# A change to a kernel

A Trainium2 kernel in raw Bass. Each change is traced through the code before it is run; then its result is given, and at the end why.

## The inputs

From the reference program:

~~~python
kernel_name = 'mk_conv_preact_d4_conv_nchw512_r2_edd2a7'
~~~

The reference program's inputs, by name, type and shape:

~~~text
x: float32 [8, 256, 32, 32]
L0_conv_in_w: float32 [256, 256]
L0_conv_in_b: float32 [256]
L0_conv_c1_w: float32 [128, 128]
L0_conv_c1_b: float32 [128]
L0_conv_c2_w: float32 [128, 128, 2, 2]
L0_conv_c2_b: float32 [128]
L0_conv_c3_w: float32 [128, 128, 2, 2]
L0_conv_c3_b: float32 [128]
L0_conv_out_w: float32 [256, 128]
L0_conv_out_b: float32 [256]
L0_conv_xw1: float32 [40, 128]
L0_conv_dtw1: float32 [128, 8]
L0_conv_dtb1: float32 [128]
L0_conv_Al1: float32 [128, 16]
L0_conv_Dv1: float32 [128]
L0_conv_g1: float32 [128]
L0_conv_be1: float32 [128]
L0_conv_xw2: float32 [40, 128]
L0_conv_dtw2: float32 [128, 8]
L0_conv_dtb2: float32 [128]
L0_conv_Al2: float32 [128, 16]
L0_conv_Dv2: float32 [128]
L0_conv_g2: float32 [128]
L0_conv_be2: float32 [128]
L0_conv_xw3: float32 [40, 128]
L0_conv_dtw3: float32 [128, 8]
L0_conv_dtb3: float32 [128]
L0_conv_Al3: float32 [128, 16]
L0_conv_Dv3: float32 [128]
L0_conv_g3: float32 [128]
L0_conv_be3: float32 [128]
L1_conv_qkv_w: float32 [768, 256]
L1_conv_qkv_b: float32 [768]
L1_conv_proj_w: float32 [256, 256]
L1_conv_proj_b: float32 [256]
L2_conv_wdw: float32 [4, 64, 1, 3, 3]
L2_conv_bdw: float32 [4, 64]
L2_conv_gdw: float32 [4, 64]
L2_conv_bedw: float32 [4, 64]
L2_conv_mdw: float32 [4, 64]
L2_conv_vdw: float32 [4, 64]
L2_conv_ws: float32 [4, 4, 1, 1]
L2_conv_bs: float32 [4]
L2_conv_gs: float32 [4]
L2_conv_bes: float32 [4]
L2_conv_ms: float32 [4]
L2_conv_vs: float32 [4]
L2_conv_wo: float32 [256, 256, 1, 1]
L2_conv_bo: float32 [256]
L2_conv_go: float32 [256]
L2_conv_beo: float32 [256]
L2_conv_mo: float32 [256]
L2_conv_vo: float32 [256]
L3_conv_w_qkv: float32 [256, 768]
L3_conv_b_qkv: float32 [768]
L3_conv_w_out: float32 [256, 256]
L3_conv_b_out: float32 [256]
L3_conv_gamma1: float32 [256]
L3_conv_beta1: float32 [256]
L3_conv_gamma2: float32 [256]
L3_conv_beta2: float32 [256]
~~~

## The kernel

This version passes the check below. Parts that the changes do not touch are left out, as marked.

~~~python
from contextlib import ExitStack
import concourse.bass as bass
from concourse import mybir
F32 = mybir.dt.float32
F32R = mybir.dt.float32r
ACT = mybir.ActivationFunctionType
ALU = mybir.AluOpType
AX = mybir.AxisListType
P = 128
B, C, HH, WW = 8, 256, 32, 32
L = HH * WW
CT = C // P
N = 512
NC = L // N
HEADS, DH = 8, 32
GH = 4
GROUPS = HEADS // GH
KT = L // P
D_IN, NST, R_DT = 128, 16, 8
DPG = P // NST
SG = D_IN // DPG
L2, L3 = L // 4, L // 16
W3 = L2 + L3
COLS = 2 * L + W3
PASS_AT = (0, L, 2 * L)
PASS_W = (L, L, W3)
# ... lines 27 to 32 left out
PHASES = GROUPS * NC
# ... lines 34 to 37 left out
PHASE_ROWS = sum(HALF_ROWS) // NC
POOL_SUMS = (0, 1, 2, 3, 5, 6)
DVE_SUMS = (0, 1, 2, 3, 4, 5, 6)
SMALL_U = 1.0 / 128
# ... lines 42 to 44 left out
WOFF, WTOT = {}, 0
# ... lines 46 to 58 left out
        self.sem, self.per = sem, per
    def __call__(self, b, k):
        return self.sem, b * self.per + k
def build(nc, x, wpack, vpack, w8, out):
    with ExitStack() as ctx:
        sb = lambda name, shape, dt=F32: ctx.enter_context(nc.sbuf_tensor(name, shape, dt))
        def sig(name, per):
            return Signal(ctx.enter_context(nc.semaphore(name)), per)
        sem = lambda name: ctx.enter_context(nc.semaphore(name))
        xin = sb("xin", [P, CT, L])
        xr = sb("xr", [P, CT, L])
        xg = sb("xg", [P, CT, L])
        W = sb("W", [P, WTOT])
        V = sb("V", [P, VTOT])
        W8 = sb("W8", [R_DT, 3, 2, P])
        Wd = sb("Wd", [P, 3, P])
# ... lines 75 to 90 left out
        mhalf = sb("mhalf", [P, 1])
# ... lines 92 to 101 left out
        PS = ctx.enter_context(nc.psum_tensor("PS", [P, 8, N], F32))
        with ExitStack() as over:
            so = lambda name, shape, dt=F32: over.enter_context(nc.sbuf_tensor(name, shape, dt))
            Brep = so("Brep", [P, COLS])
            Crep = so("Crep", [P, COLS])
            work = so("work", [P, 12, L])
            yv = so("yv", [P, 3, L])
            f1 = so("f1", [P, L])
            f23 = so("f23", [P, W3])
            dstk = so("dstk", [P, 2, COLS], F32R)
            ustk = so("ustk", [P, 2, COLS], F32R)
        with ExitStack() as over:
            so = lambda name, shape, dt=F32: over.enter_context(nc.sbuf_tensor(name, shape, dt))
# ... lines 115 to 121 left out
            mx = so("mx", [P, NC, PHASE_ROWS])
            mboth = so("mboth", [P, PHASE_ROWS])
            nm = so("nm", [PHASE_ROWS, 2, P], F32R)
        with ExitStack() as over:
            so = lambda name, shape, dt=F32: over.enter_context(nc.sbuf_tensor(name, shape, dt))
            br = so("br", [P, 2, L])
# ... lines 128 to 135 stand in the diff
        sq = PT[:, 0, :, :]
        rstd = PT[:, 1, :, :]
        w_in = W[:, WOFF["in_w"]:WOFF["in_w"] + 512].rearrange("p (k m) -> p k m", k=2)
        w_c1 = W[:, WOFF["c1"]:WOFF["c1"] + 128]
        w_c2 = W[:, WOFF["c2"]:WOFF["c2"] + 512].rearrange("p (k m) -> p k m", k=4)
        w_c3 = W[:, WOFF["c3"]:WOFF["c3"] + 512].rearrange("p (k m) -> p k m", k=4)
        w_xb = W[:, WOFF["xb"]:WOFF["xb"] + 384].rearrange("p (s m) -> p s m", s=3)
        w_xc = W[:, WOFF["xc"]:WOFF["xc"] + 384].rearrange("p (s m) -> p s m", s=3)
# ... lines 144 to 151 left out
        prepared = sem("prepared")
# ... lines 153 to 158 left out
        gn_xa, gn_xb = sig("gn_xa", 4), sig("gn_xb", 4)
        xp_ps, xp_sb = sig("xp_ps", 2), sig("xp_sb", 2)
        f1_ps, f1_sb = sig("f1_ps", 2), sig("f1_sb", 2)
        f2_ps, f2_sb = sig("f2_ps", 1), sig("f2_sb", 1)
        f3_ps, f3_sb = sig("f3_ps", 1), sig("f3_sb", 1)
        pre_ps, brep_ps, crep_ps = sig("pre_ps", 3), sig("brep_ps", 3), sig("crep_ps", 3)
# ... lines 165 to 173 stand in the diff
        dA_sb, dBx_sb = sig("dA_sb", 64), sig("dBx_sb", 48)
        scanned, hC_sb, y_ps = sig("scanned", 96), sig("hC_sb", 48), sig("y_ps", 12)
        y_sb = sig("y_sb", 6)
        lm_ps, lm_d, lm_sq, lv_ps = sig("lm_ps", 4), sig("lm_d", 4), sig("lm_sq", 4), sig("lv_ps", 4)
        lv_ln, lv_rs, ln_n = sig("lv_ln", 4), sig("lv_rs", 4), sig("ln_n", 4)
        levels = sig("levels", 10)
        z_ps, z_sb, gated = sig("z_ps", 2), sig("z_sb", 1), sig("gated", 1)
# ... lines 181 to 202 left out
        NPREP = 38
        def norm_job(k):
            return [(L, yv[:, 0, :], xg[:, 1, :], 0, 0), (L, yv[:, 1, :], xg[:, 1, :], 0, 0),
                    (W3, yv[:, 2, 0:W3], work[:, 2, 0:W3], 6, 4),
                    (W3, yv[:, 2, N:N + W3], work[:, 3, 0:W3], 7, 5)][k]
# ... lines 208 to 212 left out
        def _(sp):
# ... lines 214 to 219 left out
            def attention(b, a):
                for g in range(GROUPS):
                    n = 4 * a + 2 * g
                    def queries(j):
                        for blk, part in enumerate((0, 1, 0)):
# ... lines 225 to 230 left out
                    for j in range(GH):
                        for blk, part in enumerate((0, 0, 1)):
# ... lines 233 to 257 left out
        def _(pool):
# ... lines 259 to 268 left out
            step_(pool.affine_select(out=gv, in_=gv, compare_op=ALU.is_ge, fill=0.0, base=0,
                                     pattern=[[-8, 16], [0, 8]], channel_multiplier=1))
            step_(pool.affine_select(out=gv, in_=gv, compare_op=ALU.is_ge, fill=0.0, base=7,
                                     pattern=[[8, 16], [0, 8]], channel_multiplier=-1))
            step_(pool.memset(e8[:, :], 1.0))
            step_(pool.affine_select(out=e8[:, :], in_=e8[:, :], compare_op=ALU.is_ge, fill=0.0, base=0,
                                     pattern=[[-NST, DPG]], channel_multiplier=1))
            step_(pool.affine_select(out=e8[:, :], in_=e8[:, :], compare_op=ALU.is_ge, fill=0.0, base=NST - 1,
# ... lines 277 to 282 left out
                s4 = sel32[:, :, :].rearrange("p g (d n) -> p g d n", n=NST)
                step_(pool.affine_select(out=s4, in_=s4, compare_op=ALU.not_equal, fill=1.0, base=base,
                                         pattern=[[-8, 8], [-1, 8], [0, NST]], channel_multiplier=1))
            step_(pool.memset(mean128[:, :], 1.0 / 128))
            step_(pool.memset(mean256[:, :], 1.0 / 256))
            step_(pool.memset(ones32[:, :], 1.0))
# ... lines 289 to 318 stand in the diff
                        pool.wait_ge(*y_ps(b, (n - 6) // 4 + 1))
                    if n == 0:
# ... lines 321 to 326 stand in the diff
                    else:
                        pool.wait_ge(*scanned(b, 32 + 4 * (n - 32) + 4))
                        two = lambda t: t.rearrange("p (d w) -> p d w", d=2)[:, :, 0:W3]
                        pool.tensor_tensor(two(slot), two(h), Crep[:, None, at:at + W3].broadcast_to((P, 2, W3)),
                                           ALU.mult).then_inc(hC_sb.sem, 1)
                pool.wait_ge(*x_new(b, 4))
                one = ones32[96:98, 0:1].broadcast_to((2, HEADS * L))
                pool.tensor_tensor(KS[96:98, :, :].rearrange("p h n -> p (h n)"), one, one,
                                   ALU.mult).then_inc(ones_in.sem, 1)
                for a in range(2):
# ... lines 337 to 339 left out
                    for ph in range(PHASES - 1):
                        if ph == 2:
                            pool.wait_ge(*pv_ps(b, (PHASES * a + 1) * KT))
                        for k in range(1, len(POOL_SUMS)):
# ... lines 344 to 348 left out
                            pool.tensor_tensor(total, first, PT[:, i % 3, :, :], ALU.add).then_inc(sum_pool.sem, 1)
# ... lines 350 to 353 left out
        def _(act):
# ... lines 355 to 358 left out
            act.activation(Aneg[:, :], v("Al", 0, 3 * SG), ACT.Exp).then_inc(logged, 1)
            act.activation(tmp6, v("bn_v", 0, 6), ACT.Ln, bias=eps[:, :]).then_inc(logged, 1)
            act.wait_ge(logged, 2)
            act.activation(tmp6, tmp6, ACT.Exp, scale=-0.5).then_inc(logged, 1)
            def group_norm(b, s, X):
                act.wait_ge(*gn_gv(b, s + 1))
                act.activation(lnv, PS[:, 6, 0:2], ACT.Ln, scale=4.0 / L, bias=eps[:, :]).then_inc(gn_ln.sem, 1)
                act.wait_ge(*gn_ln(b, s + 1))
                act.activation(rs, lnv, ACT.Exp, scale=-0.5).then_inc(gn_rs.sem, 1)
                act.wait_ge(*gn_rs(b, s + 1))
                act.wait_ge(*gn_sh(b, s + 1))
                act.activation(xg[:, 1, :], X[:, 1, :], ACT.Identity, scale=rs[:, 1:2],
                               bias=sh[:, 1:2]).then_inc(gn_xb.sem, 1)
            def block0(b):
                for c in range(NC):
# ... lines 374 to 430 stand in the diff
                    act.activation(t, ybuf, ACT.Square).then_inc(lm_sq.sem, 1)
                def norm_roots(k):
                    w, ybuf, t, mb, vb = norm_job(k)
                    act.wait_ge(*lv_ps(b, k + 1))
                    src = PS[:, vb:vb + 2, :].rearrange("p a n -> p (a n)")[:, 0:w] if w > N else PS[:, vb, 0:w]
                    act.activation(t, src, ACT.Ln, bias=eps[:, :]).then_inc(lv_ln.sem, 1)
                    act.wait_ge(*lv_ln(b, k + 1))
                    act.activation(t, t, ACT.Exp, scale=-0.5).then_inc(lv_rs.sem, 1)
                act.wait_ge(*rests_in(b, 8))
                act.wait_ge(*rests_pool(b, 4))
                for n in range(3 * SG):
# ... lines 442 to 444 left out
                    dst = src = decay_of(n)
                    if ps < 2:
                        act.activation(dst, src, ACT.Exp, scale=Aneg[:, ps * SG + g:ps * SG + g + 1]).then_inc(dA_sb.sem, 1)
                    else:
                        act.activation(dst[:, 0:L2], src[:, 0:L2], ACT.Exp,
                                       scale=Aneg[:, SG + g:SG + g + 1]).then_inc(dA_sb.sem, 1)
                        act.activation(dst[:, L2:W3], src[:, L2:W3], ACT.Exp,
                                       scale=Aneg[:, 2 * SG + g:2 * SG + g + 1]).then_inc(dA_sb.sem, 1)
# ... lines 453 to 461 left out
            def chan_norm(b, s, X, gamma, beta):
# ... lines 463 to 467 left out
                for c in range(NC):
                    n = NC * s + c
                    act.wait_ge(*cv_ps(b, n + 1))
                    act.activation(rstd[:, c, :], PS[:, 2 + c, :], ACT.Ln, bias=eps[:, :]).then_inc(cv_ln.sem, 1)
                    act.wait_ge(*cv_ln(b, n + 1))
                    act.activation(rstd[:, c, :], rstd[:, c, :], ACT.Exp, scale=-0.5).then_inc(cv_rs.sem, 1)
                for c in range(NC):
                    n = NC * s + c
                    act.wait_ge(*cn_n(b, 2 * n + 2))
                    act.activation(X[:, 1, c * N:c * N + N], X[:, 1, c * N:c * N + N], ACT.Identity,
                                   scale=v(gamma, 1), bias=v(beta, 1)).then_inc(cn_xb.sem, 1)
            def attention(b, a):
                bq = ("qkv_b1", "qkv_b3")[a]
                for g in range(GROUPS):
                    for kind in range(2):
                        n = 2 * g + kind
                        act.wait_ge(*qk_ps(b, 4 * a + n + 1))
                        if g == 1:
                            for done in (stackedq, stackedk)[kind][0]:
                                act.wait_ge(*done(b, (a + 1) * 48))
                        src = PS[:, 2 * kind:2 * kind + 2, :].rearrange("p a n -> p (a n)")
                        act.activation(piece[:, kind, 0, :], src, ACT.Identity,
                                       bias=v(bq, 2 * kind + g)).then_inc(qk_head.sem, 1)
                for q in range(2):
                    act.wait_ge(*v_ps(b, 2 * a + q + 1))
                    act.activation(Vt[:, 4 * q:4 * q + 4, :].rearrange("p k c -> p (k c)"),
                                   PS[:, 2 * q:2 * q + 2, :].rearrange("p a n -> p (a n)"), ACT.Copy).then_inc(v_sb.sem, 1)
                def neg_max(ph):
# ... lines 496 to 499 left out
                    act.activation(nm[:, 0, :], PS[0:PHASE_ROWS, 6, 0:P], ACT.Copy, scale=-1.0).then_inc(nm_head.sem, 1)
                def reciprocals(j):
                    act.wait_ge(*pv_ps(b, (j + 1) * KT))
                    act.activation(lr[:, 0, :], PS[:, 1, :], ACT.Ln).then_inc(den_ln.sem, 1)
# ... lines 504 to 506 left out
                    act.activation(lr[:, 1, :], lr[:, 0, :], ACT.Exp, scale=-1.0).then_inc(den_rc.sem, 1)
                neg_max(0)
                for ph in range(PHASES):
                    for kt in range(KT):
# ... lines 511 to 513 left out
                        if i % (PHASES * KT) >= 3:
                            act.wait_ge(*pv_ps(b, i - 2))
                            done = summed(a, *divmod(i % (PHASES * KT) - 3, KT))
                            if done:
                                act.wait_ge(*(sum_pool, sum_dve)[done[0]](b, done[1]))
                        for pr in range(2):
                            act.wait_ge(*s_ps(b, 2 * i + pr + 1))
                            act.activation(PT[:, i % 3, 2 * pr:2 * pr + 2, :], PS[:, 2 + 2 * pr:4 + 2 * pr, :],
                                           ACT.Exp, scale=SCALE).then_inc(p_sb.sem, 1)
# ... lines 523 to 525 left out
            def block2(b):
                for t in range(2):
                    for c in range(NC):
                        n = 2 * t + c
                        act.wait_ge(*dw_ps(b, n + 1))
                        act.activation(br[:, t, c * N:c * N + N], PS[:, n, :], ACT.Relu, scale=binv[:, t:t + 1],
                                       bias=bbias[:, t:t + 1]).then_inc(dw_sb.sem, 1)
                for m in range(2):
                    for c in range(NC):
                        n = 2 * m + c
                        act.wait_ge(*mix_ps(b, n + 1))
                        act.activation(zm[:, m, c * N:c * N + N], PS[:, 4 + n, :], ACT.Relu, scale=binv[:, 2 + m:3 + m],
                                       bias=bbias[:, 2 + m:3 + m]).then_inc(mix_sb.sem, 1)
                for m in range(2):
                    for c in range(NC):
                        n = 2 * m + c
                        act.wait_ge(*o_ps(b, 8 + n + 1))
                        act.activation(rl[:, n, :], PS[:, n, :], ACT.Relu, scale=binv[:, 4 + m:5 + m],
                                       bias=bbias[:, 4 + m:5 + m]).then_inc(wo_sb.sem, 1)
# ... lines 545 to 561 left out
        def _(dve):
# ... lines 563 to 567 left out
            def prep(ins):
                nprep[0] += 1
                ins.then_inc(prepared, 1)
                dve.wait_ge(prepared, nprep[0])
            prep(dve.tensor_copy(sel[:, :, :], sel32[:, :, :]))
            prep(dve.tensor_scalar(Aneg[:, :], Aneg[:, :], -1.0, None, ALU.mult))
            prep(dve.tensor_tensor(binv[:, :], tmp6, v("bn_g", 0, 6), ALU.mult))
            prep(dve.tensor_tensor(bbias[:, :], v("bn_b", 0, 6), v("bn_m", 0, 6), ALU.subtract))
            prep(dve.tensor_tensor(bbias[:, :], bbias[:, :], binv[:, :], ALU.mult))
            prep(dve.tensor_tensor(bbias[:, :], bbias[:, :], v("bn_be", 0, 6), ALU.add))
            prep(dve.tensor_tensor(bes[:, 0:1], v("be", 0), v("be", 1), ALU.add))
            prep(dve.tensor_tensor(bes[:, 1:3], v("be", 1, 2), v("be", 1, 2), ALU.add))
            prep(dve.tensor_tensor(id2[:, :], ident[:, 0:64], ident[:, 64:128], ALU.add))
            for t in range(2):
                for tap in range(9):
                    prep(dve.tensor_scalar(DW[:, t, tap, :], ident[:, :], v("wdw", 9 * t + tap), None, ALU.mult))
                for o in range(4):
                    prep(dve.tensor_scalar(MX[:, t, 64 * o:64 * o + 64], id2[:, :], v("ws", 4 * t + o), None, ALU.mult))
            for s in range(3):
                dve.wait_ge(folded, s + 1)
                prep(dve.tensor_copy(Wd[:, s, :], PS[:, s, 0:P]))
# ... lines 589 to 595 left out
            def norm_sum(b, s):
                dve.wait_ge(*gn_st(b, 4 * s + 4))
                dve.tensor_reduce(msum, quarter[:, :, :, 1], AX.X, ALU.add).then_inc(gn_sum.sem, 1)
            def norm_squares(b, s):
                dve.wait_ge(*gn_gm(b, s + 1))
                dve.tensor_tensor(dev, quarter[:, :, :, 1], PS[:, 7, 0:2, None].broadcast_to((P, CT, 4)),
                                  ALU.subtract).then_inc(gn_dev.sem, 1)
                dve.wait_ge(*gn_dev(b, s + 1))
                dve.tensor_tensor(dd, dev, dev, ALU.mult).then_inc(gn_dd.sem, 1)
                dve.wait_ge(*gn_dd(b, s + 1))
                dve.scalar_tensor_tensor(out=dd, in0=dd, scalar=float(L // 4), in1=quarter[:, :, :, 2],
                                         op0=ALU.mult, op1=ALU.add).then_inc(gn_q.sem, 1)
                dve.wait_ge(*gn_q(b, s + 1))
                dve.tensor_reduce(m2, dd, AX.X, ALU.add).then_inc(gn_m2.sem, 1)
            def norm_apply(b, s, X):
                dve.wait_ge(*gn_rs(b, s + 1))
                dve.scalar_tensor_tensor(out=sh, in0=PS[:, 7, 0:2], scalar=-1.0, in1=rs, op0=ALU.mult,
                                         op1=ALU.mult).then_inc(gn_sh.sem, 1)
                dve.wait_ge(*gn_sh(b, s + 1))
                dve.tensor_scalar(xg[:, 0, :], X[:, 0, :], rs[:, 0:1], sh[:, 0:1], ALU.mult, ALU.add).then_inc(gn_xa.sem, 1)
            def group_norm(b, s, X):
                norm_sum(b, s)
                norm_squares(b, s)
                norm_apply(b, s, X)
            def block0(b):
                for c in range(NC):
                    dve.wait_ge(*f1_ps(b, c + 1))
# ... lines 623 to 675 stand in the diff
                                              ALU.subtract).then_inc(rests_in.sem, 1)
                dve.wait_ge(*brep_sb(b, 3))
                def center(k):
                    w, y, t, mb, vb = norm_job(k)
                    dve.wait_ge(*lm_ps(b, k + 1))
                    src = PS[:, mb:mb + 2, :].rearrange("p a n -> p (a n)") if w > N else PS[:, mb, 0:w]
                    dve.tensor_tensor(y, y, src, ALU.subtract).then_inc(lm_d.sem, 1)
                def scale(k):
                    w, y, t, mb, vb = norm_job(k)
                    dve.wait_ge(*lv_rs(b, k + 1))
                    dve.wait_ge(*lm_d(b, k + 1))
                    dve.tensor_tensor(y, y, t, ALU.mult).then_inc(ln_n.sem, 1)
# ... lines 688 to 692 left out
                def state_inputs(n):
                    ps, at, w = n // SG, PASS_AT[n // SG], PASS_W[n // SG]
# ... lines 695 to 697 left out
                    src = PS[:, 2:4, :].rearrange("p a n -> p (a n)")[:, 0:w]
                    dve.tensor_tensor(dBx_slot(n)[:, 0:w], src, Brep[:, at:at + w], ALU.mult).then_inc(dBx_sb.sem, 1)
                dve.wait_ge(*rests_pool(b, 4))
                state_inputs(0)
                for n in range(3 * SG):
                    ps = n // SG
                    dA, dBx, h = decay_of(n), dBx_slot(n), work[:, 4 + n % 2, :]
# ... lines 705 to 709 left out
                    if ps < 2:
                        dve.wait_ge(*dA_sb(b, n + 1))
                        if ps == 0:
                            dve.tensor_tensor_scan(h, dA, dBx, 0.0, ALU.mult, ALU.add).then_inc(scanned.sem, 1)
                        else:
                            dve.tensor_tensor_scan(h[:, ::-1], dA[:, ::-1], dBx[:, ::-1], 0.0, ALU.mult,
                                                   ALU.add).then_inc(scanned.sem, 1)
                    else:
                        dve.wait_ge(*dA_sb(b, 32 + 2 * (n - 32) + 2))
                        for a_, e_ in ((0, L2), (L2, W3)):
                            dve.tensor_tensor_scan(h[:, a_:e_], dA[:, a_:e_], dBx[:, a_:e_], 0.0, ALU.mult,
                                                   ALU.add).then_inc(scanned.sem, 1)
                            rev = slice(e_ - 1, a_ - 1 if a_ else None, -1)
                            rev_o = slice(N + e_ - 1, N + a_ - 1, -1)
                            dve.tensor_tensor_scan(h[:, rev_o], dA[:, rev], dBx[:, rev], 0.0, ALU.mult,
                                                   ALU.add).then_inc(scanned.sem, 1)
                    for k in range(2):
                        at0 = SG * (k + 1)
                        y = yv[:, k, :]
                        if n == at0 + Y_AT:
                            dve.wait_ge(*y_ps(b, 4 * k + 4))
                            dve.scalar_tensor_tensor(out=y, in0=f1[:, :], scalar=v("Dv", k),
                                                     in1=PS[:, 0:2, :].rearrange("p a n -> p (a n)"),
                                                     op0=ALU.mult, op1=ALU.add).then_inc(y_sb.sem, 1)
                        if n == at0 + CENTER_AT:
                            center(k)
                        if n == at0 + SCALE_AT:
                            scale(k)
                        if n == at0 + SCALE_AT + 2:
                            dve.wait_ge(*ln_n(b, k + 1))
                            if k == 0:
                                chain(dve.tensor_scalar(y, y, v("g", 0), bes[:, 0:1], ALU.mult, ALU.add))
                            else:
                                chain(dve.scalar_tensor_tensor(out=yv[:, 0, :], in0=y, scalar=v("g", 1), in1=yv[:, 0, :],
                                                               op0=ALU.mult, op1=ALU.add))
                dve.wait_ge(*y_ps(b, 12))
                for d in range(2):
                    for s, a_, e_ in ((1, 0, L2), (2, L2, W3)):
                        dve.scalar_tensor_tensor(out=yv[:, 2, d * N + a_:d * N + e_], in0=f23[:, a_:e_],
                                                 scalar=v("Dv", s), in1=PS[:, d, a_:e_], op0=ALU.mult,
                                                 op1=ALU.add).then_inc(y_sb.sem, 1)
# ... lines 751 to 772 left out
                dve.tensor_tensor(work[:, 11, :], y1, xg[:, 0, :], ALU.mult).then_inc(gated.sem, 1)
                for m in range(CT):
                    for c in range(NC):
# ... lines 776 to 778 left out
                        dve.scalar_tensor_tensor(out=xr[:, m, cs], in0=PS[:, n, :], scalar=v("out_b", m),
                                                 in1=xin[:, m, cs], op0=ALU.add, op1=ALU.add).then_inc(x_new.sem, 1)
# ... lines 781 to 783 left out
            def chan_norm(b, s, X, gamma, beta):
                for c in range(NC):
                    n = NC * s + c
                    dve.wait_ge(*cm_ps(b, n + 1))
                    for t in range(CT):
                        cs = slice(c * N, c * N + N)
                        dve.tensor_tensor(X[:, t, cs], X[:, t, cs], PS[:, c, :], ALU.subtract).then_inc(cm_d.sem, 1)
                for c in range(NC):
# ... lines 792 to 794 left out
                    for t in range(CT):
                        cs = slice(c * N, c * N + N)
                        dve.tensor_tensor(X[:, t, cs], X[:, t, cs], rstd[:, c, :], ALU.mult).then_inc(cn_n.sem, 1)
                    dve.wait_ge(*cn_n(b, 2 * n + 1))
                    dve.tensor_scalar(X[:, 0, cs], X[:, 0, cs], v(gamma, 0), v(beta, 0), ALU.mult,
                                      ALU.add).then_inc(cn_xa.sem, 1)
            def attention(b, a):
                bq = ("qkv_b1", "qkv_b3")[a]
                def rest(g, kind):
                    n = 2 * g + kind
                    dve.wait_ge(*qk_head(b, 4 * a + n + 1))
                    src = PS[:, 2 * kind:2 * kind + 2, :].rearrange("p a n -> p (a n)")
                    dve.scalar_tensor_tensor(out=piece[:, kind, 1, :], in0=src, scalar=v(bq, 2 * kind + g),
                                             in1=piece[:, kind, 0, :].bitcast(F32), op0=ALU.add,
                                             op1=ALU.subtract).then_inc(qk_rest.sem, 1)
                def row_max(n, cc):
                    at = n % PHASE_ROWS
# ... lines 812 to 820 left out
                def neg_max(ph):
                    dve.wait_ge(*nm_head(b, PHASES * a + ph + 1))
                    dve.scalar_tensor_tensor(out=nm[:, 1, :], in0=PS[0:PHASE_ROWS, 6, 0:P], scalar=-1.0,
                                             in1=nm[:, 0, :].bitcast(F32), op0=ALU.mult,
                                             op1=ALU.subtract).then_inc(nm_rest.sem, 1)
                def normalize(ph):
# ... lines 827 to 829 left out
                    dve.tensor_tensor(oT[:, g, cs], PS[:, 0, :], lr[:, 1, :], ALU.mult).then_inc(o_raw.sem, 1)
                    dve.wait_ge(*o_raw(b, j + 1))
                    dve.tensor_scalar(oT[:, g, cs], oT[:, g, cs], v(bq, 4 + g), None, ALU.add).then_inc(o_sb.sem, 1)
# ... lines 833 to 854 left out
                for k in range(1, len(DVE_SUMS)):
# ... lines 856 to 860 left out
                    dve.tensor_tensor(total, first, PT[:, i % 3, :, :], ALU.add).then_inc(sum_dve.sem, 1)
                normalize(ph)
            def residual(b, first, bias, between=None):
                for m in range(CT):
                    for c in range(NC):
# ... lines 866 to 868 left out
                        dve.scalar_tensor_tensor(out=xr[:, m, cs], in0=PS[:, n, :], scalar=v(bias, m),
                                                 in1=xr[:, m, cs], op0=ALU.add, op1=ALU.add).then_inc(x_new.sem, 1)
# ... lines 871 to 880 left out
            for b in range(B):
# ... lines 882 to 886 left out
                for m in range(CT):
                    for c in range(NC):
# ... lines 889 to 891 left out
                        dve.tensor_tensor(xr[:, m, cs], xr[:, m, cs], rl[:, n, :], ALU.add).then_inc(x_new.sem, 1)
# ... lines 893 to 897 left out
                for t in range(CT):
                    dve.wait_ge(*(cn_xa, cn_xb)[t](b, 2))
                    dve.tensor_tensor(xr[:, t, :], xr[:, t, :], xg[:, t, :], ALU.add).then_inc(x3n.sem, 1)
# ... lines 901 to 911 left out
        def _(pe):
# ... lines 913 to 916 left out
            pe.wait_ge(prepared, NPREP)
# ... lines 918 to 928 left out
            def linear(bank, w, m, X, c, done):
                for k in range(CT):
                    ins = pe.matmul(PS[:, bank, :], w[:, k, m * P:m * P + P], X[:, k, c * N:c * N + N],
                                    start=(k == 0), stop=(k == CT - 1))
                if done is not None:
                    ins.then_inc(done.sem, 1)
            def block0(b):
                for c in range(NC):
                    linear(c, w_in, 0, xg, c, xp_ps)
                for c in range(NC):
                    pe.wait_ge(*xp_sb(b, c + 1))
                    pe.matmul(PS[:, 2 + c, :], w_c1, yv[:, 0, c * N:c * N + N], start=True, stop=True).then_inc(f1_ps.sem, 1)
                pe.wait_ge(*f1_sb(b, 2))
                def coeff(ps, bank, w, done):
                    if ps < 2:
                        for c in range(NC):
                            ins = pe.matmul(PS[:, bank + c, :], w[:, ps, :], f1[:, c * N:c * N + N], start=True, stop=True)
                    else:
                        pe.matmul(PS[:, bank, 0:L2], w[:, 1, :], f23[:, 0:L2], start=True, stop=True)
                        ins = pe.matmul(PS[:, bank, L2:W3], w[:, 2, :], f23[:, L2:W3], start=True, stop=True)
                    ins.then_inc(done.sem, 1)
                coeff(0, 0, Wd, pre_ps)
                v1 = f1[:, :].rearrange("p (h i w j) -> p h i w j", i=2, w=WW // 2, j=2)
                for k in range(4):
                    ins = pe.matmul(PS[:, 4, 0:L2], w_c2[:, k, :], v1[:, :, k // 2, :, k % 2], start=(k == 0), stop=(k == 3))
                ins.then_inc(f2_ps.sem, 1)
                coeff(0, 2, w_xb, brep_ps)
                pe.wait_ge(*f2_sb(b, 1))
                v2 = f23[:, 0:L2].rearrange("p (h i w j) -> p h i w j", i=2, w=WW // 4, j=2)
                for k in range(4):
                    ins = pe.matmul(PS[:, 5, 0:L3], w_c3[:, k, :], v2[:, :, k // 2, :, k % 2], start=(k == 0), stop=(k == 3))
                ins.then_inc(f3_ps.sem, 1)
# ... lines 961 to 978 stand in the diff
                    if q == 4:
                        pe.wait_ge(*y_sb(b, 1))
                    if q == 8:
                        pe.wait_ge(*y_sb(b, 2))
                    for j in range(4):
                        hc = work[:, 6 + (4 * q + j) % 6, :]
                        src = hc[:, c * N:c * N + N] if ps < 2 else hc[:, c * N:c * N + W3]
                        ins = pe.matmul(PS[32 * j:32 * j + 32, c, 0:N if ps < 2 else W3], ysel[:, q % 4, :], src,
# ... lines 987 to 994 left out
                        ins = pe.matmul(PS[:, mb + c, 0:wc], mean128[:, :], ybuf[:, c * N:c * N + wc], start=True, stop=True)
                    ins.then_inc(lm_ps.sem, 1)
                def level_variances(k):
                    w, ybuf, t, mb, vb = norm_job(k)
                    pe.wait_ge(*lm_sq(b, k + 1))
                    for c in range((w + N - 1) // N):
# ... lines 1001 to 1009 stand in the diff
                    ps, at, w = n // SG, PASS_AT[n // SG], PASS_W[n // SG]
                    g = scan_group(n)
                    if n % SG == 0:
                        pe.wait_ge(*rests_in(b, (2, 4, 8)[ps]))
                        pe.wait_ge(*rests_pool(b, (2, 4, 4)[ps]))
                    for kind, (stk, done) in enumerate(((ustk, u_ps), (dstk, d_ps))):
# ... lines 1016 to 1020 left out
                        for c in range((w + N - 1) // N):
                            wc = min(N, w - c * N)
                            ins = pe.matmul(PS[:, slot + c, 0:wc], sel[:, g % 8, :], stk[:, g // 8, at + c * N:at + c * N + wc],
                                            start=True, stop=True)
                        ins.then_inc(done.sem, 1)
# ... lines 1026 to 1046 left out
                for m in range(CT):
                    for c in range(NC):
                        pe.matmul(PS[:, 2 * m + c, :], w_out[:, m * P:m * P + P], work[:, 11, c * N:c * N + N],
# ... lines 1050 to 1061 left out
            def attention(b, a, X):
                wq, kd = w_qkv[a], 96
                def project_qk(g, kind, c):
                    linear(2 * kind + c, wq, 2 * kind + g, X, c, qk_ps if c == NC - 1 else None)
# ... lines 1066 to 1183 left out
            def block2(b):
                for t in range(2):
                    for c in range(NC):
                        n = 2 * t + c
                        top = c * (HH // NC)
                        for hh, (ky, kx), (y0, y1, x0, x1), first, last in windows(t, c):
                            dy, dx = (ky - 1) * RATES[2 * t + hh], (kx - 1) * RATES[2 * t + hh]
                            dst = PS[64 * hh:64 * hh + 64, n, :].rearrange("p (h w) -> p h w", w=WW)[:, y0 - top:y1 - top, x0:x1]
                            src = xg[:, t, :].rearrange("p (h w) -> p h w", w=WW)[:, y0 + dy:y1 + dy, x0 + dx:x1 + dx]
# ... lines 1193 to 1248 left out
        for hh in range(2):
# ... lines 1250 to 1301 left out
~~~

## The check

Each version is built for the chip and then run in the instruction-level simulator with its race detector on. The run must end, and the outputs must be finite and agree with the reference within bounds. A version can fail by a data race, a semaphore race, a deadlock, NaN or inf, wrong values, a read of memory that it has not written, or a refusal by the build. The simulator fills memory that was never written with NaN and refuses most reads of bytes that still belong to an earlier tile. The race detector takes semaphore waits and drains, with what follows from them, as order. Queue order serves between TensorE's matmuls and transposes, except in the row-tile case below; on another engine it does not order a compute instruction's write after an earlier compute instruction's read, whatever the distance. It also counts as data races, when nothing orders them, two engines on one PSUM bank and 32-partition quadrant, reads included; two matmuls from different row tiles of one tiling mode into one bank and quadrant; and two Pool instructions in which different Q7 cores both read or both write the same 16 partitions, the cores being counted from each operand's start partition. A wait on an engine's compute instruction covers its earlier compute instructions. Most reads of SBUF or PSUM bytes last written under another tensor's name are refused, padding included.

## Change 1, to the kernel above

~~~diff
--- before.py
+++ after.py
@@ -128,8 +128,14 @@
             zm = so("zm", [P, 2, L])
             rl = so("rl", [P, 4, N])
         acc = piece.rearrange("p a b n -> p (a b n)").bitcast(F32).rearrange("p (s j n) -> p s j n", s=2, j=GH)
-        pair = lambda a, e: lambda ps: (work[:, a, :], yv[:, e, :])[ps % 2][:, 0:PASS_W[ps]]
-        cut_of, dl_of, ux_of = pair(6, 2), pair(7, 0), pair(8, 1)
+        triple = lambda a, e, s, k: lambda ps: (a, e, work[:, s, k * W3:k * W3 + W3])[ps]
+        pos_of, ln_of, one_of = (triple(work[:, a, :], work[:, e, :], 0, k) for k, (a, e) in enumerate(((4, 5), (2, 3), (9, 6))))
+        poly_of = triple(work[:, 10, :], work[:, 7, :], 1, 0)
+        small_of = triple(work[:, 11, :], work[:, 11, :], 1, 1)
+        ux_of = triple(work[:, 8, :], yv[:, 1, :], 1, 2)
+        dl_bank = (0, 6, 0)
+        dl_of = lambda ps: (PS[:, dl_bank[ps]:dl_bank[ps] + 2, :].rearrange("p a n -> p (a n)") if ps < 2
+                            else PS[:, dl_bank[ps], 0:W3])
         decay_of = lambda n: PS[:, 4 + 2 * (n % 2):6 + 2 * (n % 2), :].rearrange("p a n -> p (a n)")
         dBx_slot = lambda n: (work[:, 2, :], work[:, 3, :], yv[:, 2, :])[n % 3]
         sel32 = work[:, 0, :].rearrange("p (g m) -> p g m", g=8)
@@ -165,9 +171,9 @@
         brep_sb, crep_sb = sig("brep_sb", 3), sig("crep_sb", 3)
         sp_abs, sp_pos, sp_exp, sp_one = sig("sp_abs", 4), sig("sp_pos", 4), sig("sp_exp", 3), sig("sp_one", 3)
         sp_ln, sp_cut, sp_sum = sig("sp_ln", 3), sig("sp_cut", 3), sig("sp_sum", 3)
-        sp_q, sp_qu, sp_poly, sp_big, sp_one_of = (sig(n, 3) for n in ("sp_q", "sp_qu", "sp_poly", "sp_big", "sp_one_of"))
-        step, stepx, stepx_short = sig("step", 3), sig("stepx", 2), sig("stepx_short", 1)
-        heads_d, heads_u = sig("heads_d", 8), sig("heads_u", 4)
+        sp_q, sp_qu, sp_poly, sp_small, sp_one_of = (sig(n, 3) for n in ("sp_q", "sp_qu", "sp_poly", "sp_small", "sp_one_of"))
+        step, stepx = sig("step", 3), sig("stepx", 3)
+        heads_d, heads_u = sig("heads_d", 6), sig("heads_u", 6)
         rests_in = sig("rests_in", 8)
         rests_pool = sig("rests_pool", 4)
         d_ps, u_ps = sig("d_ps", 48), sig("u_ps", 48)
@@ -289,30 +295,13 @@
             step_(pool.memset(eps[:, :], 1e-5))
             step_(pool.memset(mhalf[:, :], -0.5))
             def sample(b):
-                def rests(ps):
+                for ps in range(2):
                     at, w = PASS_AT[ps], PASS_W[ps]
-                    pool.wait_ge(*(sp_qu(b, 2) if ps == 0 else stepx(b, 2)))
                     pool.wait_ge(*heads_u(b, 2 * ps + 2))
                     for hh in range(2):
-                        if hh == 1:
-                            pool.wait_ge(*rests_pool(b, 2 * ps + 1))
                         r, ro = slice(64 * hh, 64 * hh + 64), slice(64 - 64 * hh, 128 - 64 * hh)
                         pool.tensor_tensor(ustk[ro, hh, at:at + w], ux_of(ps)[r, :], ustk[r, hh, at:at + w].bitcast(F32),
                                            ALU.subtract).then_inc(rests_pool.sem, 1)
-                for ps in range(2):
-                    at, w = PASS_AT[ps], PASS_W[ps]
-                    tu, qu = work[:, ps % 2, 0:w], work[:, 10, 0:w]
-                    pool.wait_ge(*sp_q(b, ps + 1))
-                    pool.tensor_tensor(qu, qu, tu, ALU.mult).then_inc(sp_qu.sem, 1)
-                    if ps >= 1:
-                        rests(ps - 1)
-                    if ps >= 1:
-                        pool.wait_ge(*rests_pool(b, 2 * ps))
-                    pool.wait_ge(*step(b, ps + 1))
-                    pool.wait_ge(*f1_sb(b, 2))
-                    pool.tensor_tensor(ux_of(ps), dl_of(ps), f1[:, :], ALU.mult).then_inc(stepx.sem, 1)
-                rests(1)
-                pool.wait_ge(*rests_pool(b, 4))
                 for n in range(3 * SG):
                     ps, at = n // SG, PASS_AT[n // SG]
                     if n >= 6:
@@ -321,6 +310,8 @@
                         pool.wait_ge(*crep_sb(b, 3))
                     slot = work[:, 6 + n % 6, :]
                     h = work[:, 4 + n % 2, :]
+                    if n == 0:
+                        pool.wait_ge(*rests_pool(b, 4))
                     if ps < 2:
                         pool.wait_ge(*scanned(b, n + 1))
                         pool.tensor_tensor(slot, h, Crep[:, at:at + L], ALU.mult).then_inc(hC_sb.sem, 1)
@@ -374,57 +365,73 @@
                     act.wait_ge(*xp_ps(b, c + 1))
                     act.activation(yv[:, 0, c * N:c * N + N], PS[:, c, :], ACT.Identity,
                                    bias=v("in_b", 0)).then_inc(xp_sb.sem, 1)
+                parts = lambda ps: ((0, PASS_W[ps], ps),) if ps < 2 else ((0, L2, 1), (L2, W3, 2))
+                n_parts = (1, 2, 4)
+                def magnitude(ps):
+                    dl, pos = dl_of(ps), pos_of(ps)
+                    act.wait_ge(*pre_ps(b, ps + 1))
+                    for a_, e_, s in parts(ps):
+                        act.activation(pos[:, a_:e_], dl[:, a_:e_], ACT.Relu, bias=v("dtb", s)).then_inc(sp_pos.sem, 1)
+                    for a_, e_, s in parts(ps):
+                        act.activation(dl[:, a_:e_], dl[:, a_:e_], ACT.Abs, bias=v("dtb", s)).then_inc(sp_abs.sem, 1)
+                def decayed(ps):
+                    act.wait_ge(*sp_abs(b, n_parts[ps]))
+                    act.activation(dl_of(ps), dl_of(ps), ACT.Exp, scale=-1.0).then_inc(sp_exp.sem, 1)
+                def quadratic(ps):
+                    act.wait_ge(*sp_exp(b, ps + 1))
+                    act.activation(poly_of(ps), dl_of(ps), ACT.Identity, scale=1.0 / 3, bias=mhalf[:, :]).then_inc(sp_q.sem, 1)
+                def logarithm(ps):
+                    act.activation(one_of(ps), dl_of(ps), ACT.Identity, bias=1.0).then_inc(sp_one.sem, 1)
+                    act.activation(ln_of(ps), dl_of(ps), ACT.Ln, bias=1.0).then_inc(sp_ln.sem, 1)
+                def coefficient(ps, dst, src_ps, done, bank):
+                    at, w = PASS_AT[ps], PASS_W[ps]
+                    act.wait_ge(*src_ps(b, ps + 1))
+                    src = PS[:, bank:bank + 2, :].rearrange("p a n -> p (a n)") if ps < 2 else PS[:, bank, 0:W3]
+                    act.activation(dst[:, at:at + w], src, ACT.Copy).then_inc(done.sem, 1)
+                def head_of_step(ps):
+                    at, w = PASS_AT[ps], PASS_W[ps]
+                    act.wait_ge(*step(b, ps + 1))
+                    for hh in range(2):
+                        r = slice(64 * hh, 64 * hh + 64)
+                        act.activation(dstk[r, hh, at:at + w], dl_of(ps)[r, :], ACT.Copy).then_inc(heads_d.sem, 1)
                 def head_of_input(ps):
                     at, w = PASS_AT[ps], PASS_W[ps]
                     act.wait_ge(*stepx(b, ps + 1))
                     for hh in range(2):
                         r = slice(64 * hh, 64 * hh + 64)
                         act.activation(ustk[r, hh, at:at + w], ux_of(ps)[r, :], ACT.Copy).then_inc(heads_u.sem, 1)
-                for ps in range(3):
-                    at, w = PASS_AT[ps], PASS_W[ps]
-                    tu, tl = work[:, ps % 2, 0:w], work[:, 2 + ps % 2, 0:w]
-                    act.wait_ge(*pre_ps(b, ps + 1))
-                    if ps == 2:
-                        act.wait_ge(*step(b, 1))
-                    if ps < 2:
-                        src = PS[:, (0, 6)[ps]:(0, 6)[ps] + 2, :].rearrange("p a n -> p (a n)")
-                        act.activation(tu, src, ACT.Abs, bias=v("dtb", ps)).then_inc(sp_abs.sem, 1)
-                    else:
-                        act.activation(tu[:, 0:L2], PS[:, 4, 0:L2], ACT.Abs, bias=v("dtb", 1)).then_inc(sp_abs.sem, 1)
-                        act.activation(tu[:, L2:W3], PS[:, 4, L2:W3], ACT.Abs, bias=v("dtb", 2)).then_inc(sp_abs.sem, 1)
-                    for a_, e_, bias in (((0, w, v("dtb", ps)),) if ps < 2 else ((0, L2, v("dtb", 1)), (L2, W3, v("dtb", 2)))):
-                        if ps < 2:
-                            act.activation(work[:, 4 + ps, :], src, ACT.Relu, bias=bias).then_inc(sp_pos.sem, 1)
-                        else:
-                            act.activation(work[:, 4, a_:e_], PS[:, 4, a_:e_], ACT.Relu, bias=bias).then_inc(sp_pos.sem, 1)
-                    if ps == 0:
-                        act.wait_ge(*f2_ps(b, 1))
-                        act.activation(f23[:, 0:L2], PS[:, 4, 0:L2], ACT.Identity, bias=v("c2_b")).then_inc(f2_sb.sem, 1)
-                    act.wait_ge(*sp_abs(b, (1, 2, 4)[ps]))
-                    act.activation(tu, tu, ACT.Exp, scale=-1.0).then_inc(sp_exp.sem, 1)
-                    act.wait_ge(*sp_exp(b, ps + 1))
-                    if ps == 2:
-                        act.wait_ge(*sp_sum(b, 1))
-                    act.activation(tl, tu, ACT.Ln, bias=1.0).then_inc(sp_ln.sem, 1)
-                    if ps == 0:
-                        act.wait_ge(*f3_ps(b, 1))
-                        act.activation(f23[:, L2:W3], PS[:, 5, 0:L3], ACT.Identity, bias=v("c3_b")).then_inc(f3_sb.sem, 1)
-                    if ps >= 1:
-                        act.wait_ge(*sp_cut(b, ps))
-                        act.wait_ge(*sp_poly(b, ps))
-                    act.activation(work[:, 9, 0:w], tu, ACT.Identity, bias=1.0).then_inc(sp_one.sem, 1)
-                    act.activation(work[:, 10, 0:w], tu, ACT.Identity, scale=1.0 / 3, bias=mhalf[:, :]).then_inc(sp_q.sem, 1)
-                    for dst, src_ps, done, bank in ((Brep, brep_ps, brep_sb, (2, 0, 6)), (Crep, crep_ps, crep_sb, (4, 2, 0))):
-                        act.wait_ge(*src_ps(b, ps + 1))
-                        src = PS[:, bank[ps]:bank[ps] + 2, :].rearrange("p a n -> p (a n)")[:, 0:w]
-                        act.activation(dst[:, at:at + w], src, ACT.Copy).then_inc(done.sem, 1)
-                    if ps == 1:
-                        head_of_input(0)
+                magnitude(0)
+                act.wait_ge(*f2_ps(b, 1))
+                act.activation(f23[:, 0:L2], PS[:, 4, 0:L2], ACT.Identity, bias=v("c2_b")).then_inc(f2_sb.sem, 1)
+                decayed(0)
+                quadratic(0)
+                act.wait_ge(*f3_ps(b, 1))
+                act.activation(f23[:, L2:W3], PS[:, 5, 0:L3], ACT.Identity, bias=v("c3_b")).then_inc(f3_sb.sem, 1)
+                logarithm(0)
+                coefficient(0, Brep, brep_ps, brep_sb, 2)
+                coefficient(0, Crep, crep_ps, crep_sb, 4)
+                magnitude(1)
+                decayed(1)
+                head_of_step(0)
+                quadratic(1)
+                logarithm(1)
+                head_of_input(0)
+                coefficient(1, Brep, brep_ps, brep_sb, 2)
+                coefficient(1, Crep, crep_ps, crep_sb, 4)
+                magnitude(2)
+                decayed(2)
+                quadratic(2)
+                logarithm(2)
+                head_of_step(1)
+                coefficient(2, Brep, brep_ps, brep_sb, 1)
+                coefficient(2, Crep, crep_ps, crep_sb, 4)
+                head_of_input(1)
                 act.wait_ge(*z_ps(b, 2))
                 act.activation(xg[:, 0, :], PS[:, 2:4, :].rearrange("p a n -> p (a n)"), ACT.Silu,
                                bias=v("in_b", 1)).then_inc(z_sb.sem, 1)
                 act.preload_act_table_set("natural_log_exp_and_others")
-                head_of_input(1)
+                head_of_step(2)
+                head_of_input(2)
                 def norm_squares(k):
                     w, ybuf, t, mb, vb = norm_job(k)
                     act.wait_ge(*lm_d(b, k + 1))
@@ -623,53 +630,41 @@
                     dve.tensor_scalar(f1[:, c * N:c * N + N], PS[:, 2 + c, :], v("c1_b"), None, ALU.add).then_inc(f1_sb.sem, 1)
                 for ps in range(3):
                     at, w = PASS_AT[ps], PASS_W[ps]
-                    tu, tl = work[:, ps % 2, 0:w], work[:, 2 + ps % 2, 0:w]
-                    pos, cut, dl = work[:, 4 + ps % 2, 0:w], cut_of(ps), dl_of(ps)
-                    one, qu, big = work[:, 9, 0:w], work[:, 10, 0:w], work[:, 11, 0:w]
+                    dl, small_u, poly, ux = dl_of(ps), small_of(ps), poly_of(ps), ux_of(ps)
                     dve.wait_ge(*sp_exp(b, ps + 1))
-                    dve.tensor_scalar(big, tu, SMALL_U, None, ALU.is_ge).then_inc(sp_big.sem, 1)
+                    dve.tensor_scalar(small_u, dl, SMALL_U, None, ALU.is_lt).then_inc(sp_small.sem, 1)
+                    dve.wait_ge(*sp_q(b, ps + 1))
+                    dve.tensor_tensor(poly, poly, dl, ALU.mult).then_inc(sp_qu.sem, 1)
+                    dve.wait_ge(*sp_qu(b, ps + 1))
+                    dve.scalar_tensor_tensor(out=poly, in0=poly, scalar=1.0, in1=dl, op0=ALU.add,
+                                             op1=ALU.mult).then_inc(sp_poly.sem, 1)
                     dve.wait_ge(*sp_one(b, ps + 1))
-                    dve.scalar_tensor_tensor(out=cut, in0=one, scalar=-1.0, in1=tu, op0=ALU.add,
+                    dve.wait_ge(*sp_ln(b, ps + 1))
+                    dve.scalar_tensor_tensor(out=dl, in0=one_of(ps), scalar=-1.0, in1=dl, op0=ALU.add,
                                              op1=ALU.subtract).then_inc(sp_cut.sem, 1)
                     dve.wait_ge(*sp_cut(b, ps + 1))
-                    dve.tensor_tensor(cut, tl, cut, ALU.subtract).then_inc(sp_sum.sem, 1)
-                    if ps == 2:
-                        dve.wait_ge(*sp_q(b, 3))
-                        dve.tensor_tensor(qu, qu, tu, ALU.mult).then_inc(sp_qu.sem, 1)
-                    dve.wait_ge(*sp_qu(b, ps + 1))
-                    if ps == 1:
-                        dve.wait_ge(*f1_ps(b, 2))
-                    if ps == 2:
-                        dve.wait_ge(*stepx(b, 1))
-                    dve.scalar_tensor_tensor(out=dl, in0=qu, scalar=1.0, in1=tu, op0=ALU.add,
-                                             op1=ALU.mult).then_inc(sp_poly.sem, 1)
+                    dve.tensor_tensor(dl, ln_of(ps), dl, ALU.subtract).then_inc(sp_sum.sem, 1)
                     dve.wait_ge(prepared, NPREP)
-                    dve.wait_ge(*sp_big(b, ps + 1))
+                    dve.wait_ge(*sp_small(b, ps + 1))
                     dve.wait_ge(*sp_sum(b, ps + 1))
                     dve.wait_ge(*sp_poly(b, ps + 1))
-                    dve.copy_predicated(dl, big.bitcast(mybir.dt.int32), cut).then_inc(sp_one_of.sem, 1)
+                    dve.copy_predicated(dl, small_u.bitcast(mybir.dt.int32), poly).then_inc(sp_one_of.sem, 1)
                     dve.wait_ge(*sp_pos(b, (1, 2, 4)[ps]))
                     dve.wait_ge(*sp_one_of(b, ps + 1))
-                    dve.tensor_tensor(dl, dl, pos, ALU.add).then_inc(step.sem, 1)
+                    dve.tensor_tensor(dl, dl, pos_of(ps), ALU.add).then_inc(step.sem, 1)
                     dve.wait_ge(*step(b, ps + 1))
-                    for hh in range(2):
-                        r = slice(64 * hh, 64 * hh + 64)
-                        dve.tensor_copy(dstk[r, hh, at:at + w], dl[r, :]).then_inc(heads_d.sem, 1)
+                    if ps == 0:
+                        dve.wait_ge(*f1_sb(b, 2))
+                    if ps == 2:
+                        dve.wait_ge(*f3_sb(b, 1))
+                    dve.tensor_tensor(ux, dl, f1[:, :] if ps < 2 else f23[:, :], ALU.mult).then_inc(stepx.sem, 1)
                     dve.wait_ge(*heads_d(b, 2 * ps + 2))
                     for hh in range(2):
                         r, ro = slice(64 * hh, 64 * hh + 64), slice(64 - 64 * hh, 128 - 64 * hh)
                         dve.tensor_tensor(dstk[ro, hh, at:at + w], dl[r, :], dstk[r, hh, at:at + w].bitcast(F32),
                                           ALU.subtract).then_inc(rests_in.sem, 1)
                     if ps == 2:
-                        ux = ux_of(2)
-                        dve.wait_ge(*rests_pool(b, 2))
-                        dve.wait_ge(*f3_sb(b, 1))
-                        dve.tensor_tensor(ux, dl, f23[:, :], ALU.mult).then_inc(stepx_short.sem, 1)
-                        dve.wait_ge(*stepx_short(b, 1))
-                        for hh in range(2):
-                            r = slice(64 * hh, 64 * hh + 64)
-                            dve.tensor_copy(ustk[r, hh, at:at + w], ux[r, :]).then_inc(heads_d.sem, 1)
-                        dve.wait_ge(*heads_d(b, 8))
+                        dve.wait_ge(*heads_u(b, 6))
                         for hh in range(2):
                             r, ro = slice(64 * hh, 64 * hh + 64), slice(64 - 64 * hh, 128 - 64 * hh)
                             dve.tensor_tensor(ustk[ro, hh, at:at + w], ux[r, :], ustk[r, hh, at:at + w].bitcast(F32),
@@ -961,18 +956,18 @@
                 coeff(1, 6, Wd, pre_ps)
                 pe.wait_ge(*f3_sb(b, 1))
                 coeff(0, 4, w_xc, crep_ps)
-                pe.wait_ge(*sp_abs(b, 1))
-                pe.wait_ge(*sp_pos(b, 1))
-                coeff(1, 0, w_xb, brep_ps)
                 pe.wait_ge(*brep_sb(b, 1))
-                coeff(1, 2, w_xc, crep_ps)
+                coeff(1, 2, w_xb, brep_ps)
                 pe.wait_ge(*crep_sb(b, 1))
-                coeff(2, 4, Wd, pre_ps)
-                pe.wait_ge(*sp_abs(b, 2))
-                pe.wait_ge(*sp_pos(b, 2))
-                coeff(2, 6, w_xb, brep_ps)
+                coeff(1, 4, w_xc, crep_ps)
+                pe.wait_ge(*rests_in(b, 2))
+                coeff(2, 0, Wd, pre_ps)
+                coeff(2, 1, w_xb, brep_ps)
                 pe.wait_ge(*brep_sb(b, 2))
-                coeff(2, 0, w_xc, crep_ps)
+                for c in range(NC):
+                    linear(2 + c, w_in, 1, xg, c, z_ps)
+                pe.wait_ge(*crep_sb(b, 2))
+                coeff(2, 4, w_xc, crep_ps)
                 def sum_states(q, c):
                     ps = q // 4
                     pe.wait_ge(*hC_sb(b, 4 * q + 4))
@@ -1001,9 +996,6 @@
                         wc = min(N, w - c * N)
                         ins = pe.matmul(PS[:, vb + c, 0:wc], mean128[:, :], t[:, c * N:c * N + wc], start=True, stop=True)
                     ins.then_inc(lv_ps.sem, 1)
-                pe.wait_ge(*crep_sb(b, 2))
-                for c in range(NC):
-                    linear(2 + c, w_in, 1, xg, c, z_ps)
                 pe.wait_ge(*crep_sb(b, 3))
                 pe.wait_ge(*z_sb(b, 1))
                 for n in range(3 * SG):
~~~

### Trace

1. Hunks in order.
- Names: `dl_of(0)` becomes PSUM banks 0-1, `dl_of(1)` banks 6-7, `dl_of(2)` bank 0 with 320 columns. `pos_of`, `ln_of`, `one_of`, `poly_of`, `small_of`, `ux_of` are slots of `work` and `yv`, or W3 thirds of `work[:, 0, :]` and `work[:, 1, :]`.
- Semaphores: `sp_big` becomes `sp_small`, `stepx_short` goes, `stepx` counts 3, `heads_d` and `heads_u` count 6 each.
- Pool: the `qu` and `ux` products go, as does the wait between `hh` 0 and 1. A wait on `rests_pool(b, 4)` appears at n == 0.
- ACT: helpers `magnitude`, `decayed`, `quadratic`, `logarithm`, `coefficient`, `head_of_step`, `head_of_input` are called in a fixed list.
- DVE: the softplus chain is now in place on PSUM `dl`, `ux` is computed here, and `dstk` heads move to ACT.
- PE: brep1 goes to banks 2-3, crep1 to 4-5, pre2 to 0, brep2 to 1, z to 2-3 and crep2 to 4. The later z block is removed.

2. Aliases and PE banks. For b, xp uses banks 0-1, f1 uses 2-3, pre0 uses 0-1, f2 uses 4, brep0 uses 2-3, f3 uses 5, pre1 uses 6-7 and crep0 uses 4-5. brep1 into 2-3 comes after `brep_sb(b, 1)`, and crep1 into 4-5 after `crep_sb(b, 1)`. z into 2-3 follows `brep_sb(b, 2)`, and crep2 into bank 4 follows `crep_sb(b, 2)`. pre2 into bank 0 and brep2 into bank 1 follow `rests_in(b, 2)`, which DVE raises after its last reads of `dl_of(0)`. Those DVE reads stand behind `heads_d(b, 2)`, so ACT has also finished with banks 0-1. The PE reuse is closed.

3. Legality. Each DVE op on `dl` has at most one PSUM tensor input: `in0=poly, in1=dl`; `in0=one_of(ps), in1=dl`; `ln_of(ps), dl`; `dl, pos_of(ps)`. The Trainium skill's PSUM page allows one PSUM input per VectorE instruction and requires 4-byte write dtypes, and these writes are fp32. `copy_predicated` has its output in PSUM and both inputs in SBUF. Here Pool touches `ux_of`, `ustk`, `slot`, `h` and `Crep`, all SBUF. Nothing illegal is visible.

4. Could it deadlock? ACT stops first at `pre_ps(b, 1)`, then `f2_ps`, then `sp_abs(b, 1)`. In `head_of_step(0)` it waits `step(b, 1)`. DVE raises that after `sp_exp(b,1)`, `sp_q(b,1)`, `sp_one(b,1)`, `sp_ln(b,1)` and `sp_pos(b,1)`, all issued by ACT earlier. DVE then waits `heads_d(b, 2)`, which ACT supplies in that same call. `magnitude(1)` needs `pre_ps(b, 2)`, which PE issues before any of these new waits. `magnitude(2)` needs `rests_in(b, 2)`, raised after `heads_d` 2. `head_of_step(1)` needs `step(b, 2)`, whose inputs come from `quadratic(1)` and `logarithm(1)` before it. `head_of_input(2)` needs `stepx(b, 3)`, and DVE reaches it from `step(b, 3)` and `f3_sb`. `heads_u(b, 6)` follows. Counts are `sp_abs` and `sp_pos` 1+1+2=4, `heads_d` 6 and `heads_u` 6, matching their `per` values. No cycle is found.

5. Does removing the Pool wait between halves matter? For hh = 0 the reads start at partition 0 and the write starts at 64. For hh = 1 the reads start at 64 and the write starts at 0. Counting cores from each start, the two instructions' reads cover disjoint partitions, and so do their writes. Their byte ranges in `ustk` (slots 0 and 1) and in `ux` (halves) are also disjoint. The 128-partition products that follow stand behind `pool.wait_ge(*rests_pool(b, 4))`. Closed.

6. `magnitude(0)` on ACT: Relu reads `dl[:, 0:1024]`, which is banks 0-1, into `work[:, 4, :]` and raises `sp_pos`. The next instruction is Abs with output `dl[:, 0:1024]`. Is there a wait between them? The only one printed is `act.wait_ge(*pre_ps(b, ps + 1))`, before both. The check says that queue order on ACT does not order a write after an earlier read, so this overwrite of bytes that Relu reads is unordered. ps = 1 on banks 6-7 is the same. For ps = 2 the two Relus read 0:256 and 256:320, and the two Abs write the same ranges, also without a wait on `sp_pos`. In the earlier version Abs wrote `tu` in SBUF, so no such pair existed.

7. DVE, ps = 0: `poly = (poly + 1) * dl` reads `dl` and raises `sp_poly` to 1. Next come waits on `sp_one(b, 1)` and `sp_ln(b, 1)`, both ACT semaphores, and then the write `out=dl`. Neither wait follows the poly instruction, because ACT's `logarithm(0)` waits on nothing from DVE. `sp_poly` is waited for only before `copy_predicated`. This is a second unordered write after a read. The earlier read by `tensor_scalar(small_u, ...)` is covered, since `sp_qu` is waited for and stands after it.

8. Two engines on one bank. After `sp_exp(b, 1)`, DVE issues `tensor_scalar(small_u, dl, ...)`, which reads banks 0-1. ACT after the same semaphore runs `quadratic(0)`, also reading `dl_of(0)`. Does anything order them? DVE waits `sp_q` only after the small-value test, and ACT waits nothing from DVE. Likewise DVE's `poly * dl` follows only `sp_q(b, 1)`, while `logarithm(0)` reads banks 0-1 twice. The PSUM page says that ScalarE and VectorE on one bank and quadrant collide, reads included, and the check counts it as a data race. All four quadrants are shared. ps = 1 repeats this on banks 6-7 and ps = 2 on bank 0.

9. The other bank neighbours, briefly. In ps = 2, PE writes brep2 into bank 1 while ACT and DVE work on bank 0, so those do not meet. ACT's `head_of_step(0)` reads banks 0-1 after `step(b, 1)`. DVE's `ux` product also reads `dl` after `step(b, 1)`, with only `f1_sb` added, and waits `heads_d` later. That is one more unordered pair of reads on the same banks.

10. Weighing. Operands, counts and progress hold. Values would be right if each instruction completed in queue order, so the race detector speaks first. In the first sample, the ACT Relu/Abs pair on banks 0-1 is met first, unordered on every schedule, followed by the ACT/DVE reads of the same banks and the DVE overwrite of `dl`. The forecast is a data race.

Verdict before the run: it fails with a data race (chance of passing: 4 in 100).

### Result

The version failed with a data race.

~~~text
PsumBankConflict: PSUM bank conflict (core 0): Activation READ(PS) and the earlier DVE READ(PS) both use PSUM bank 0, partitions 0-31, and nothing orders them: the earlier instruction is DVE instruction #52 and engine Activation is only synchronized with DVE instructions through #51.
Prior Instruction I-9414 : DVE TensorScalarPtr wait:S[sp_exp]>=1 out=[dt.float32@work_set+11264:[[12288, 128], [1, 1024]]] in=[dt.float32@PS_set:[[4096, 128], [1, 1024]], 0.0078125] op0=AluOpType.is_lt reverse0=False op1=AluOpType.bypass reverse1=False apply_transpose=False is_tensor_scalar_addr=False is_scalar_tensor_tensor=False is_tensor_tensor_scan=False negate_second_output=False  update:S[sp_small]++1
Current Instruction I-3205 : ACT Activation wait:S[sp_exp]>=1 out=[dt.float32@work_set+10240:[[12288, 128], [1, 1024]]] in=[dt.float32@PS_set:[[4096, 128], [1, 1024]], dt.float32@mhalf_set:[[1, 128], [1, 1]], 0.3333333333333333, 0] func=ActivationFunctionType.Identity  update:S[sp_q]++1
~~~

## Trying a fix

Step 8 found this fault: DVE #52, I-9414, is the `SMALL_U` test, and ACT's I-3205 is `quadratic(0)`. Both read bank 0 behind `sp_exp` at 1; ACT knows DVE only through #51. Steps 6, 7 and 9 name the sibling pairs mended here too.

~~~diff
--- before.py
+++ after.py
@@ -373,4 +373,5 @@
                     for a_, e_, s in parts(ps):
                         act.activation(pos[:, a_:e_], dl[:, a_:e_], ACT.Relu, bias=v("dtb", s)).then_inc(sp_pos.sem, 1)
+                    act.wait_ge(*sp_pos(b, n_parts[ps]))
                     for a_, e_, s in parts(ps):
                         act.activation(dl[:, a_:e_], dl[:, a_:e_], ACT.Abs, bias=v("dtb", s)).then_inc(sp_abs.sem, 1)
@@ -391,5 +392,5 @@
                 def head_of_step(ps):
                     at, w = PASS_AT[ps], PASS_W[ps]
-                    act.wait_ge(*step(b, ps + 1))
+                    act.wait_ge(*stepx(b, ps + 1))
                     for hh in range(2):
                         r = slice(64 * hh, 64 * hh + 64)
@@ -632,5 +633,5 @@
                     at, w = PASS_AT[ps], PASS_W[ps]
                     dl, small_u, poly, ux = dl_of(ps), small_of(ps), poly_of(ps), ux_of(ps)
-                    dve.wait_ge(*sp_exp(b, ps + 1))
+                    dve.wait_ge(*sp_ln(b, ps + 1))
                     dve.tensor_scalar(small_u, dl, SMALL_U, None, ALU.is_lt).then_inc(sp_small.sem, 1)
                     dve.wait_ge(*sp_q(b, ps + 1))
@@ -639,6 +640,5 @@
                     dve.scalar_tensor_tensor(out=poly, in0=poly, scalar=1.0, in1=dl, op0=ALU.add,
                                              op1=ALU.mult).then_inc(sp_poly.sem, 1)
-                    dve.wait_ge(*sp_one(b, ps + 1))
-                    dve.wait_ge(*sp_ln(b, ps + 1))
+                    dve.wait_ge(*sp_poly(b, ps + 1))
                     dve.scalar_tensor_tensor(out=dl, in0=one_of(ps), scalar=-1.0, in1=dl, op0=ALU.add,
                                              op1=ALU.subtract).then_inc(sp_cut.sem, 1)
~~~

ACT finishes all its reads of a `dl` before DVE starts, and returns only after `stepx`, so the engines alternate on each bank. `sp_pos` and `sp_poly` order the two overwrites, and `sp_ln` covers the earlier `sp_one`. `stepx` needs only `f1_sb` or `f3_sb` beyond `step`, both issued earlier, so no cycle appears. The remaining risk is PE's reuse of banks 6-7 at n == 1, which rests on left-out slot waits, likely on `dBx_sb`. Chance of passing: 82 in 100.

The patched version passed the check.

The pass confirms the forecast, though the patched version was not run on a chip. The `sp_ln` and `stepx` waits cure the bank conflicts. They give up DVE's early `small_u` test beside ACT's reads, and the head copies' start before `ux` ends. The `sp_pos` and `sp_poly` waits follow the stated rule. For banks 6-7 at n == 1, the forecast guessed at left-out slot waits; the pass names none.

## Why change 1 failed

The deciding rule is in the check's text and on the PSUM page of the Trainium skill: accesses by two engines to one bank and 32-partition quadrant collide if they happen at the same time, reads included, and the check counts them as a race where nothing orders them.

In the kernel before the change ACT wrote Abs to `tu` in `work`, and `big` and `qu` were made from that SBUF copy, so these reads never met in PSUM.

A chip would be harmed if the reads overlap: the page reports `PSUM_COLLISION` and wrong data for ScalarE read against VectorE read. This kernel was not run there.

The trace in hindsight. The forecast of a data race was right, and step 8 decided it, naming the reported pair.

Step 10 is wrong in "is met first". `quadratic(0)` waits for `sp_exp`, so the Relu/Abs pair of `magnitude(0)` had already gone through ACT when the run stopped, and it was not reported. That leaves step 6's "this overwrite of bytes that Relu reads is unordered" without support from the run, although it follows the check's stated rule.

Step 7's overwrite of `dl` after the `poly` read and step 9's pair of `ux` against `head_of_step` come later than the stop. The patched version orders both, along with step 6's pair. Its pass supports steps 3 and 4 for the shared code.

To carry over. When an intermediate moves from SBUF into PSUM in place, list every access to it by TensorE, ScalarE and VectorE, and check that each cross-engine pair on one bank and quadrant is ordered by a wait or by what follows from waits, read against read included.
